# A change to a kernel

A Trainium2 kernel in raw Bass for eight cores. Each change is traced through the code before it is run; then its result is given, and at the end why.

## The inputs

From the reference program:

~~~python
kernel_name = 'mk_prb_d2_jaxref_r8_d1d3a8'
~~~

The reference program's inputs, by name, type and shape, before any split over the cores:

~~~text
L0_attn_x: float32 [4, 1024, 128]
L0_attn_WQ: float32 [128, 128]
L0_attn_WK: float32 [128, 128]
L0_attn_WO: float32 [128, 128]
L0_attn_Winv: float32 [128, 128]
L0_attn_U_b: float32 [128, 64]
L0_attn_V_b: float32 [128, 64]
L0_attn_W_b: float32 [128, 64]
L0_attn_bias_b: float32 [128]
L0_attn_U_t: float32 [128, 64]
L0_attn_V_t: float32 [128, 64]
L0_attn_W_t: float32 [128, 64]
L0_attn_X_t: float32 [128, 64]
L0_attn_bias_t: float32 [128]
L0_attn_alpha_bi: float32 []
L0_attn_alpha_tri: float32 []
L0_ffn_W1: float32 [8, 128, 512]
L0_ffn_b1: float32 [8, 512]
L0_ffn_W2: float32 [8, 256, 128]
L0_ffn_b2: float32 [8, 128]
L0_ffn_Wr: float32 [128, 8]
L0_ffn_br: float32 [8]
L1_attn_c_attn_w: float32 [128, 384]
L1_attn_c_attn_b: float32 [384]
L1_attn_c_proj_w: float32 [128, 128]
L1_attn_c_proj_b: float32 [128]
L1_ffn_w_freq_real: float32 [128, 128]
L1_ffn_w_freq_imag: float32 [128, 128]
L1_ffn_bias: float32 [128]
~~~

## The kernel

This version passes the check below. Parts that the changes do not touch are left out, as marked.

~~~python
from contextlib import ExitStack
import numpy as np
import concourse.bass as bass
from concourse import mybir
F32 = mybir.dt.float32
F32R = mybir.dt.float32r
ALU = mybir.AluOpType
ACT = mybir.ActivationFunctionType
AX = mybir.AxisListType
B, T, D, R = 4, 1024, 128, 64
E, HF = 8, 256
NH, HD = 16, 8
ST = 4
MASK = -10000.0
FAR = -1.0e38
EPS = 1e-5
N_CORES = 8
HALVES = N_CORES // B
P = 128
OWN = T // HALVES
NO = OWN // P
NG = OWN // ST
NTL = NO + 1
TOK = NTL * P
NX = NO + ST
# ... lines 26 to 32 stand in the diff
SCALE = float(np.float32(1) / np.sqrt(np.float32(HD)))
LN1 = (slice(0, 3), slice(3, NX))
KW = 2 * NG + P
HG = 4
GH = NH // HG
KQ = 3 * HD
KM = KQ + 2
KC = TOK + NG
PARTS = ("local", "own", "other")
# ... lines 42 to 45 left out
def columns(pack):
    at, out = 0, {}
# ... lines 48 to 52 left out
    def __init__(self, eng, sem):
        self.eng, self.sem, self.n = eng, sem, 0
    def __call__(self, ins):
        self.n += 1
        ins.then_inc(self.sem, 1)
        self.eng.wait_ge(self.sem, self.n)
# ... lines 59 to 81 stand in the diff
        more = u + 1 < UNITS
        steps += [("A", u + 1, 2)] * more
        steps += [("S", u, 0)]
        steps += [("A", u + 1, 3)] * more
        steps += [("S", u, 1)]
        if u:
            steps += [("P", u - 1, i) for i in range(len(PARTS))] + [("O", u - 1, 0)]
        steps += [("S", u, 2)]
# ... lines 90 to 104 stand in the diff
PIECE = {step[1:]: n for n, step in enumerate(s for s in ALL_STEPS if s[0] == "K")}
DVE_PIECE = PIECE[0, 2]
def fill_banks():
    steps = sum(kind in MISC for kind, _, _ in ALL_STEPS)
# ... lines 109 to 118 stand in the diff
SLOTS = 4
class Walk:
    def run(self, do, steps):
        for step in steps:
            self.step = step
            do(self, *step)
    def fills(self):
        return FILL_OF[self.step]
    def misc(self):
        return FILLS[self.fills()][0]
# ... lines 129 to 132 left out
def build(nc, a, out):
    with ExitStack() as ctx:
        def sb(name, shape, dt=F32):
            return ctx.enter_context(nc.sbuf_tensor(name, shape, dt))
# ... lines 137 to 139 left out
        bank = [banks[:, i, :] for i in range(8)]
# ... lines 141 to 145 left out
        e_ = {k: early[:, v] for k, v in early_at.items()}
        w = {k: pack0[:, v] for k, v in pack0_at.items()}
        w1 = {k: pack1[:, v] for k, v in pack1_at.items()}
        ident = e_["ident"]
        B1 = pack0_at["b1"].start
        b1 = w["b1"].rearrange("p (k e) -> p k e", e=E)
        stats, ln = sb("stats", [P, NX, 6]), sb("ln", [P, 7, NX])
        moments = sb("moments", [P, NX, 2])
# ... lines 154 to 160 stand in the diff
        KE = GH * KC // (2 * HF)
        W1h, W1l = ([W1s[:, (k * KE + e) if e < KE else 2 * KE + k * (E - KE) + e - KE, :] for e in range(E)]
                    for k in range(2))
        UB, UTb = sb("UB", [P, D]), sb("UTb", [R + E + 1, D])
        L, Lh, Ll = sb("L", [P, 6 * R]), sb("Lh", [P, 7 * R], F32R), sb("Ll", [P, 7 * R], F32R)
        zh, zl = sb("zh", [P, TOK], F32R), sb("zl", [P, TOK], F32R)
# ... lines 167 to 173 left out
        sil, actT = sb("sil", [P, 2, CW]), sb("actT", [P, 2, 2, CW])
        identr = sb("identr", [P, P], F32R)
        xn2, xn2T = sb("xn2", [P, NTL, D]), sb("xn2T", [P, TOK])
        xn2h, xn2l = sb("xn2h", [P, TOK], F32R), sb("xn2l", [P, TOK], F32R)
        wreph, wrepl = sb("wreph", [P, 2, NH, 32], F32R), sb("wrepl", [P, 2, NH, 32], F32R)
        wrep = w1["wrep"].rearrange("p (k h e) -> p k h e", k=2, h=NH)
# ... lines 180 to 198 stand in the diff
        free = experts[:, :, :].rearrange("p e n -> p (e n)")
        pT = free[:, 0:8 * 512].rearrange("p (u q) -> p u q", u=8)
        onum = free[:, 8 * 512:9 * 512].rearrange("p (u q) -> p u q", u=2)
        on = free[:, 9 * 512:10 * 512].rearrange("p (t d) -> p t d", t=NO)
        oT = free[:, 10 * 512:11 * 512].rearrange("p (k q) -> p k q", k=PAIRS)
        xo_in, xh_ready, xn2h_ready = sem("xo_in"), sem("xh_ready"), sem("xn2h_ready")
# ... lines 205 to 208 left out
        g_chain, d_chain = sem("g_chain"), sem("d_chain")
        g_const, mask_ready, warm_ready = sem("g_const"), sem("mask_ready"), sem("warm_ready")
        rank_ready, rank_ps, rows_ready, kz_copied = sem("rank_ready"), sem("rank_ps"), sem("rows_ready"), sem("kz_copied")
        shift_ps, shift_sb, shifted = sem("shift_ps"), sem("shift_sb"), sem("shifted")
        twice_ready = sem("twice_ready")
        w_ps, w_used, last_ready = sem("w_ps"), sem("w_used"), sem("last_ready")
# ... lines 215 to 228 left out
        xn2_ready, xn2_ps, xn2T_ready, xn2l_ready = sem("xn2_ready"), sem("xn2_ps"), sem("xn2T_ready"), sem("xn2l_ready")
        wreph_ready, wrepl_ready, identr_ready = sem("wreph_ready"), sem("wrepl_ready"), sem("identr_ready")
        m_ps, m_used = sem("m_ps"), {b: sem(f"m_used{b}") for b in FILLS_OF}
        hp_ready = sem("hp_ready")
        qk_ready, k_rows, kz_clear = sem("qk_ready"), [sem(f"k_rows{g}") for g in range(HG)], sem("kz_clear")
        k0_ready = sem("k0_ready")
        a_ps, a_used, n_hi, n_ready, qm_ready = sem("a_ps"), sem("a_used"), sem("n_hi"), sem("n_ready"), sem("qm_ready")
        v_ready, s_ps, p_ready, p_used = sem("v_ready"), sem("s_ps"), sem("p_ready"), sem("p_used")
        on_ready, rd_ready, on_done = sem("on_ready"), sem("rd_ready"), sem("on_done")
# ... lines 238 to 243 left out
        def strided(lo, hi):
            return slice(TOK + lo // ST, TOK + min(hi, OWN) // ST)
        def every(lo, hi):
            return slice(ST - 1, min(hi, OWN) - lo, ST)
        def converted(piece):
# ... lines 249 to 261 stand in the diff
        def _(sp):
            sp.dma_start(x[:, LN1[0], :], a["x"][:, LN1[0], :]).then_inc(x_in, 16)
            sp.dma_start(early[:, :], a["early"]).then_inc(early_in, 16)
            sp.dma_start(experts[:, 0, 0:2 * HF], a["experts"][0][:, 0:2 * HF]).then_inc(first_in, 16)
            sp.dma_start(x[:, LN1[1], :], a["x"][:, LN1[1], :]).then_inc(xo_in, 16)
            for e in range(E):
                part = slice(0 if e else 2 * HF, 2 * HF + 2 * D)
                sp.dma_start(experts[:, e, part], a["experts"][e][:, part]).then_inc(expert_in[e], 16)
                if e == 1:
                    sp.dma_start(pack0[:, 0:B1], a["pack0"][:, 0:B1]).then_inc(pack0_in, 16)
                if e == 3:
                    sp.dma_start(rcount[:, :], a["rcount"]).then_inc(rcount_in, 16)
            sp.dma_start(pack1[:, :], a["pack1"]).then_inc(pack1_in, 16)
            def layer1(wk, kind, g, i):
                if kind == "K" and wk.piece() == max(PIECE[g, m] for m, v in enumerate(PIECES[g]) if v[0] == "K"):
                    sp.wait_ge(*converted(wk.piece()))
                    if g >= KZ:
# ... lines 279 to 290 stand in the diff
            sp.wait_ge(kz_copied, 2 * 16)
            wk.run(layer1, GAP_STEPS + STEPS)
            for i, part in enumerate((slice(0, 2), slice(2, 3), slice(3, 4))):
                sp.wait_ge(out_ready, i + 1)
                sp.dma_start(out[:, part, :], x[:, part, :]).then_inc(out_done, 16)
            sp.wait_ge(out_done, 3 * 16)
        @block.scalar
        def _(act):
            S = nc.scalar
            def xn2_out(c):
                act.wait_ge(xn2_ps, c + 1)
                S.activation(xn2h[:, cols[c]], bank[X2B[c]][:, 0:width[c]], ACT.Copy).then_inc(xn2h_ready, 1)
            def xn2T_out(c):
                act.wait_ge(xn2l_ready, c + 1)
                S.activation(xn2T[:, cols[c]], bank[X2B[c]][:, 0:width[c]], ACT.Copy).then_inc(xn2T_ready, 1)
            def high(e):
                act.wait_ge(expert_in[e] if e else first_in, 16)
                S.activation(W1h[e], experts[:, e, 0:2 * HF], ACT.Copy).then_inc(w1h_ready, 1)
            def xT_out(c):
                act.wait_ge(xl_ready, c + 1)
                S.activation(xnT[:, cols[c]], bank[6 + c][:, 0:width[c]], ACT.Copy).then_inc(xT_ready, 1)
            def xh_out(c):
                act.wait_ge(xT_ps, c + 1)
                S.activation(xh[:, cols[c]], bank[6 + c][:, 0:width[c]], ACT.Copy).then_inc(xh_ready, 1)
            def layer1(wk, kind, g, i):
                if kind == "K":
# ... lines 317 to 321 left out
                    act.wait_ge(identr_ready, 4)
# ... lines 323 to 325 left out
                    elif side == "Q":
                        S.activation(kt[piece % SLOTS][:, 0:n], o, ACT.Identity, scale=SCALE, bias=bqs[:, g:g + 1])
                    else:
                        S.activation(kt[piece % SLOTS][:, 0:n], o, ACT.Identity, bias=w1["bqk"][:, HG + g:HG + g + 1])
                    k = "QK".index(side)
                    S.activation(hp[piece % SLOTS][:, 0:n], o, ACT.Identity, scale=(lowq[:, :], e_["low"][:, 1:2])[k],
# ... lines 332 to 358 stand in the diff
                    normalised[g] = (w_used, g + 1)
                elif kind == "X":
                    act.wait_ge(turned_ps, 1)
                    S.activation(oT[:, g, 0:P], bank[UB1[0]][:, 0:P], ACT.Copy).then_inc(turned_sb[0], 1)
                elif kind == "U":
                    misc_full(act, wk)
                    S.activation(oT[:, g, :], bank[wk.misc()][:, 0:PW], ACT.Copy).then_inc(m_used[wk.misc()], 1)
# ... lines 366 to 374 left out
            def weights_out():
                act.wait_ge(pack0_in, 16)
                S.activation(bb[:, 0:1], w["bias_b"], ACT.Identity, scale=w["al_bi"], bias=w["bias_b"]).then_inc(bb_ready, 1)
# ... lines 378 to 380 left out
                S.activation(woT[:, :], bank[6][:, 2 * R:2 * R + D], ACT.Copy).then_inc(set1_sb, 1)
                act.wait_ge(bb_ready, 1)
                S.activation(bb[:, 1:2], w["bias_t"], ACT.Identity, scale=w["al_tri"], bias=bb[:, 0:1]).then_inc(bb_ready, 1)
            def others():
                act.wait_ge(ln_ready, 2)
                for t in range(NTL, NX):
                    S.activation(xst[:, t, :], x[:, t, :], ACT.Identity, scale=ln[:, 5, t:t + 1],
                                 bias=ln[:, 6, t:t + 1]).then_inc(xno_ready, 1)
                act.wait_ge(early_in, 16)
                S.activation(identr[:, :], ident, ACT.Copy).then_inc(identr_ready, 1)
            def folded():
# ... lines 392 to 397 left out
                S.activation(b2a[0:1, :], bank[7][0:1, D:2 * D], ACT.Copy).then_inc(set2_sb, 1)
            def z_high(c):
                act.wait_ge(z_ready, 2 * c + 1)
                S.activation(zh[:, cols[c]], z[:, cols[c]], ACT.Copy).then_inc(zh_ready, 1)
            def half_difference():
                act.wait_ge(dif_ready, 1)
                S.activation(gs[:, 3, :], gs[:, 2, :], ACT.Tanh, scale=0.5).then_inc(tanh_ready, 1)
            def routing_out():
# ... lines 406 to 408 left out
                S.activation(w9T[:, 512:TOK], bank[6][R + 32:R + 32 + E + 1, 0:P], ACT.Copy).then_inc(w9T_ready, 1)
            for c in range(2):
                n = width[c]
                for e in range(E):
                    for j in range(2):
# ... lines 414 to 419 left out
                        S.activation(sil[:, u % 2, 0:n], bank[2 * (u % 2)][:, 0:n], ACT.Silu,
                                     bias=b1[:, j, e:e + 1]).then_inc(sil_ready, 1)
# ... lines 422 to 435 left out
                    if e == R_AT[c]:
# ... lines 437 to 439 left out
                        S.activation(sa[:, 0:n], bank[6][:, 0:n], ACT.Copy).then_inc(r_act, 1)
                    if e == R_AT[c] + 1:
                        act.wait_ge(r_ps, c * 5 + 3)
                        S.activation(sc[:, 0:n], bank[6][0:R, 0:n], ACT.Copy).then_inc(r_act, 1)
                        if c == 0:
                            routing_out()
                    if c == 0 and 0 < e < E - 2:
                        high(e + 2)
                    if c == 0 and e in (3, 4):
                        z_high(e - 3)
                    if c == 0 and e == E - 1:
# ... lines 451 to 457 stand in the diff
                        act.wait_ge(identr_ready, 3)
                        S.activation(bl[:, 0, :], bqs[:, :], ACT.Identity, scale=e_["low"][:, 0:1]).then_inc(identr_ready, 1)
                    if c == 1 and e == 1:
# ... lines 461 to 467 stand in the diff
                    if c == 1 and e == LN2_AT + 1:
                        xn2T_out(0)
                        act.wait_ge(shift_ps, 1)
                        S.activation(shift[:, :], bank[7][:, 0:D], ACT.Copy).then_inc(shift_sb, 1)
                    if c == 1 and e == QK_AT:
# ... lines 473 to 476 left out
            S.activation(aT[:, :, :], bank[2][:, 0:2 * D].rearrange("p (k n) -> p k n", k=2), ACT.Copy,
                         scale=1.0 / D).then_inc(g_sb, 1)
            wk.run(layer1, GAP_STEPS[1:2])
            act.wait_ge(g_ps, 2)
            S.activation(G[:, :], bank[2][:, 2 * D:3 * D], ACT.Copy).then_inc(g_sb, 1)
# ... lines 482 to 486 left out
        @block.gpsimd
        def _(pool):
            G_ = nc.gpsimd
            link = Chain(pool, g_chain)
            link(G_.memset(power[:, :], -0.5))
# ... lines 492 to 498 stand in the diff
            def low(e):
                pool.wait_ge(w1h_ready, e + 1)
                G_.tensor_tensor(W1l[e], experts[:, e, 0:2 * HF], W1h[e].bitcast(F32),
                                 ALU.subtract).then_inc(w1l_ready, 1)
            root(LN1[0], 1)
# ... lines 504 to 508 left out
            pool.wait_ge(xno_ready, ST - 1)
            G_.tensor_tensor(gsum[:, 0, :], xst[:, NO, :], xst[:, NO + 1, :], ALU.add)
            link(G_.tensor_tensor(gsum[:, 1, :], xst[:, NO + 2, :], xst[:, NO + 3, :], ALU.add))
            G_.tensor_tensor(gsum[:, 2, :], gsum[:, 0, :], gsum[:, 1, :], ALU.add).then_inc(gsum_ready, 1)
# ... lines 513 to 516 left out
            G_.tensor_tensor(Ll[:, 6 * R:7 * R], w["xt"], Lh[:, 6 * R:7 * R].bitcast(F32), ALU.subtract).then_inc(Ll_ready, 1)
            def z_low(c):
                pool.wait_ge(zh_ready, c + 1)
                G_.tensor_tensor(zl[:, cols[c]], z[:, cols[c]], zh[:, cols[c]].bitcast(F32), ALU.subtract).then_inc(zl_ready, 1)
# ... lines 521 to 525 left out
            def masks_transposed():
# ... lines 527 to 531 left out
                G_.tensor_copy(pick[:, 60:60 + NO], ident[:, NO:2 * NO])
                link(G_.affine_select(out=rank[:, :], in_=rank[:, :], compare_op=ALU.is_ge, fill=MASK,
                                      base=0, pattern=[[-1, 2 * NO], [0, NG // (2 * NO)]], channel_multiplier=1))
                link(G_.affine_select(out=rank[:, :], in_=rank[:, :], compare_op=ALU.not_equal, fill=FAR,
                                      base=0, pattern=[[-1, 2 * NO], [0, NG // (2 * NO)]], channel_multiplier=1))
# ... lines 537 to 545 stand in the diff
                for half in range(2):
                    for k in range(PAIRS):
                        for t in range(2):
# ... lines 549 to 558 stand in the diff
            def masks_global():
                G_.affine_select(out=mask1[:, :, 0:NG], in_=mask1[:, :, 0:NG], compare_op=ALU.is_ge, fill=MASK,
                                 base=-(ST - 1), pattern=[[P, NO], [-ST, NG]], channel_multiplier=1)
                pool.wait_ge(early_in, 16)
                G_.tensor_tensor(mask1[:, :, NG:2 * NG], ones[:, 0:NO * NG].rearrange("p (t k) -> p t k", t=NO),
                                 e_["otherm"].unsqueeze(2).broadcast_to([P, NO, NG]), ALU.mult)
            def masks_local():
# ... lines 566 to 570 left out
                pool.sem_inc(mask_ready, 1)
# ... lines 572 to 581 left out
            root(slice(*CHUNKS[0]), 3)
            def layer1(wk, kind, g, i):
                if kind == "K" and wk.piece() != DVE_PIECE:
                    side, lo, hi = PIECES[g][i]
                    piece, n = wk.piece(), hi - lo
# ... lines 587 to 593 stand in the diff
                    if side == "K" and lo < OWN:
                        at = every(lo, hi)
                        G_.tensor_tensor(ks[:, g % 2, strided(lo, hi)], halves[0][:, at], halves[1][:, at].bitcast(F32),
                                         ALU.subtract)
                    G_.tensor_tensor(dst, halves[0], halves[1].bitcast(F32), ALU.subtract).then_inc(qk_ready, 1)
                elif kind == "Y" and i == 1:
                    pool.wait_ge(shift_sb, 1)
                    pool.wait_ge(m_used[wk.misc()], wk.of_bank() + 1)
# ... lines 602 to 609 left out
        def _(dve):
            link = Chain(dve, d_chain)
# ... lines 612 to 717 left out
            for c, (lo, hi) in enumerate(CHUNKS):
                n = width[c]
                for e in range(E):
# ... lines 721 to 748 left out
                    if c == 0 and e == 4:
                        V.tensor_reduce(twice[:, 0:1], ident[:, ST - 1:P:ST], AX.X, ALU.add).then_inc(twice_ready, 1)
                        dve.wait_ge(twice_ready, 1)
                        V.tensor_scalar(twice[:, 1:2], twice[:, 0:1], 1.0, None, ALU.add).then_inc(twice_ready, 1)
# ... lines 753 to 783 left out
            def layer1(wk, kind, g, i):
                if kind == "K" and wk.piece() == DVE_PIECE:
# ... lines 786 to 795 left out
                    dve.sem_inc(m_used[wk.misc()], 1)
                elif kind == "Y":
                    lo, hi = CHUNKS[0] if i == 0 else (CHUNKS[1][0], NO)
                    misc_full(dve, wk)
                    V.tensor_tensor(x[:, lo:hi, :], x[:, lo:hi, :],
                                    bank[wk.misc()][:, 0:(hi - lo) * D].rearrange("p (t d) -> p t d", d=D),
                                    ALU.add).then_inc(m_used[wk.misc()], 1)
                elif kind == "A":
                    tile, n = 2 * (g % PAIRS) + i // 2, 4 * g + i
                    if n == 0:
                        dve.wait_ge(mask_ready, 3)
                    dve.wait_ge(a_ps, n + 1)
# ... lines 808 to 819 left out
                elif kind == "N":
                    top4 = mx[:, g % 2, :, :]
                    hi, lo = nm[:, g % 2, :, :, KQ], nm[:, g % 2, :, :, KQ + 1]
                    dve.wait_ge(a_used, 2 * GH * (g + 1))
# ... lines 824 to 827 left out
                elif kind == "M":
                    misc_full(dve, wk)
                    if g >= 2:
                        dve.wait_ge(s_ps, SETS * (g - 1))
                    V.tensor_tensor(qm[:, g % 2, :], bank[wk.misc()][:, 0:PW],
                                    qs[:, g // PAIRS, pair(g % PAIRS)].bitcast(F32), ALU.add).then_inc(qm_ready, 1)
                    dve.wait_ge(qm_ready, g + 1)
                    dve.sem_inc(m_used[wk.misc()], 1)
# ... lines 836 to 842 stand in the diff
                    for t in range(2):
                        V.tensor_tensor(on[:, 2 * p + t, heads * GH * HD:(heads + 1) * GH * HD]
                                        .rearrange("p (r e) -> p r e", r=GH), sums[:, t, :, 0:HD],
                                        inv[:, t, :, :].broadcast_to([P, GH, HD]), ALU.mult).then_inc(last_ready, 1)
                elif kind == "X":
                    dve.wait_ge(turned_ps, 2)
                    V.tensor_copy(oT[:, g, P:2 * P], bank[UB1[1]][:, 0:P]).then_inc(turned_sb[1], 1)
                elif kind in "TW":
                    heads, p = g // PAIRS, g % PAIRS
                    if kind == "W":
                        dve.wait_ge(w_ps, g + 1)
# ... lines 854 to 860 stand in the diff
                    dve.wait_ge(rd_ready, g + 1)
                    V.tensor_tensor(on[:, 2 * p:2 * p + 2, heads * GH * HD:(heads + 1) * GH * HD]
                                    .rearrange("p t (r e) -> p t r e", r=GH),
                                    sums[:, :, :, 0:HD], inv.broadcast_to([P, 2, GH, HD]), ALU.mult).then_inc(used, 1)
                elif kind == "F" and g == 1:
                    dve.wait_ge(f_ps, g + i + 1)
                    V.tensor_tensor(x[:, 2 + i, :], x[:, 2 + i, :], bank[FB1[i]][:, 0:D], ALU.add).then_inc(out_ready, 1)
                elif kind == "F":
                    tiles = slice(2 * g, 2 * g + 2)
# ... lines 870 to 883 left out
        def _(pe):
            def mm(o, l, r_, first=True, last=True, **k):
                return pe.matmul(o, l, r_, start=first, stop=last, **k)
# ... lines 887 to 906 left out
            def inverses():
# ... lines 908 to 910 left out
                pe.transpose(bank[6][:, 2 * R:2 * R + D], w["WO"], ident).then_inc(set1_ps, 1)
# ... lines 912 to 925 left out
            def others_sum():
                pe.wait_ge(gsum_ready, 1)
                pe.wait_ge(set2_sb, 1)
                pe.transpose(bank[7][:, 3 * D:4 * D], gsum[:, 2, :], ident).then_inc(gT_ps, 1)
# ... lines 930 to 967 left out
            def layer1(wk, kind, g, i):
                heads, p = g // PAIRS, g % PAIRS
                tiles = [slice(k * P, (k + 1) * P) for k in range(NO)]
                if kind in MISC:
                    if wk.of_bank():
                        pe.wait_ge(m_used[wk.misc()], wk.of_bank())
# ... lines 974 to 976 left out
                if kind == "K":
                    side, lo, hi = PIECES[g][i]
                    k, n = "QK".index(side), hi - lo
                    wh, wl = (v[:, k, GH * g:GH * (g + 1), :].rearrange("p h e -> p (h e)") for v in (wreph, wrepl))
                    chunk = 1 if hi <= 3 * P else 2
                    pe.wait_ge(xn2h_ready, chunk)
                    mm(o[:, 0:n], wh, xn2h[:, lo:hi], True, False)
                    mm(o[:, 0:n], wl, xn2h[:, lo:hi], False, False)
# ... lines 985 to 995 stand in the diff
                    n = 4 * g + i
                    if n == 0:
# ... lines 998 to 1004 stand in the diff
                            pe.wait_ge(*converted(PIECE[heads, m]))
                    if n == 1:
                        pe.wait_ge(g_sb, 2)
                        pe.wait_ge(xn2T_ready, 2)
                    if n >= 2:
# ... lines 1010 to 1012 left out
                    if g == 0:
                        for k, keys in enumerate((slice(TOK, KC), slice(OWN, TOK), tiles[tile])):
                            for m in range(2):
                                r = 2 * (i % 2) + m
                                rows = slice(32 * r, 32 * r + 32)
                                last = mm(bank[AB[n % 2][m]][:, k * P:(k + 1) * P], qs[rows, heads, tiles[tile]],
                                          ks[rows, 0, keys], k == 0, k == 2, skip_group_check=True)
# ... lines 1020 to 1030 stand in the diff
                        last = mm(o[:, tiles[t]], nm[:, g % 2, t, :, :].rearrange("p r e -> p (r e)"), identr[:, :])
# ... lines 1032 to 1038 stand in the diff
                    if n < len(SB):
                        pe.wait_ge(m_used[b], FILLS_OF[b])
                    elif before is None:
                        pe.wait_ge(a_used, 2 * GH * UNITS)
                    else:
# ... lines 1044 to 1064 stand in the diff
                            pe.wait_ge(*v)
                    if i == 0 and g:
                        pe.wait_ge(on_ready, g)
# ... lines 1068 to 1096 stand in the diff
                        pe.wait_ge(g_sb, 2)
                    pe.wait_ge(xn2T_ready, i + 1)
                    for t in range(lo, hi):
                        last = mm(o[:, tiles[t - lo]], xn2T[:, tiles[t]], G[:, :])
                    last.then_inc(m_ps, 1)
                elif kind == "X":
                    for t in range(2):
                        pe.wait_ge(last_ready, t + 1)
                        pe.transpose(bank[UB1[t]][:, 0:P], on[:, 2 * g + t, :], ident).then_inc(turned_ps, 1)
                elif kind == "F" and g == 1:
                    pe.wait_ge(turned_sb[i], 1)
                    mm(bank[FB1[i]][:, 0:D], oT[:, g, tiles[i]], w1["cproj"]).then_inc(f_ps, 1)
                elif kind == "U":
                    pe.wait_ge(*normalised[UNITS - PAIRS + g])
                    for t in range(2):
                        last = pe.transpose(o[:, tiles[t]], on[:, 2 * g + t, :], ident)
                    last.then_inc(m_ps, 1)
                    turned[g] = (m_used[wk.misc()], wk.of_bank() + 1)
                elif kind == "F":
                    pe.wait_ge(*turned[g])
                    pe.wait_ge(a_used, 2 * GH * UNITS)
# ... lines 1118 to 1120 left out
            def project(o, at, high, low):
                mm(o, Lh[:, at:at + 2 * R], high, True, False)
                mm(o, Ll[:, at:at + 2 * R], high, False, False)
                mm(o, Lh[:, at:at + 2 * R], low, False, True).then_inc(r_ps, 1)
            values, normalised, turned, wk = [], {}, {}, Walk()
            for c, (lo, hi) in enumerate(CHUNKS):
                n, xc, zc = width[c], (xh[:, cols[c]], xl[:, cols[c]]), (zh[:, cols[c]], zl[:, cols[c]])
                pe.wait_ge(xh_ready, c + 1)
                for e in range(E):
# ... lines 1130 to 1146 left out
                    if e == R_AT[c] + 1:
                        pe.wait_ge(r_act, c * 2 + 1)
                        project(bank[6][:, 0:n], 2 * R, *xc)
                        if c == 0:
                            pe.wait_ge(w9_ready, 1)
                            for t in range(NTL):
                                row, at = (R, t * P) if t < 4 else (R + 32, 0)
# ... lines 1154 to 1166 left out
                    if c == 1 and e == QK_AT:
                        pe.wait_ge(r_dve, 8)
                        pe.wait_ge(xn2T_ready, 1)
# ... lines 1170 to 1179 left out
                    if c == 1 and e == 0:
# ... lines 1181 to 1184 left out
                        pe.transpose(bank[6][:, P:2 * P], w1["bv"], ident).then_inc(rank_ps, 1)
                    if c == 1 and e == LN2_AT:
                        pe.wait_ge(r_dve, 8)
                        mm(bank[7][:, 0:D], ones[0:2, 0:P], bias2[:, 0:D], True, False)
                        mm(bank[7][:, 0:D], bvT[:, :], w1["cproj"], False, True).then_inc(shift_ps, 1)
# ... lines 1190 to 1208 left out
            pe.wait_ge(identr_ready, 3)
            busy(BUSY, 1)
            wk.run(layer1, STEPS[2:])
def constants(half):
# ... lines 1213 to 1217 left out
    own = 1.0 / (half * OWN + np.arange(1, OWN + 1))
    other = 1.0 / ((1 - half) * OWN + ST * np.arange(1, NG + 1))
# ... lines 1220 to 1228 left out
def kernel(**inputs):
# ... lines 1230 to 1235 left out
    sp = {n[7:]: v for n, v in a.items() if n.startswith("L1_ffn_")}
    def rows(v, n=1):
# ... lines 1238 to 1258 left out
    for core in range(N_CORES):
        b, half = divmod(core, HALVES)
        made = constants(half)
        own, other = (l0["x"][b, h * OWN:(h + 1) * OWN] for h in (half, 1 - half))
        other = other.reshape(NG, ST, D)
        tiles = np.concatenate([own.reshape(NO, P, D).transpose(1, 0, 2), other[:, ST - 1:], other[:, :ST - 1]], 1)
# ... lines 1265 to 1276 left out
    for core in range(N_CORES):
        b, half = divmod(core, HALVES)
        y[b, half * OWN:(half + 1) * OWN] = got.results[core]["out_dram"].transpose(1, 0, 2).reshape(OWN, D)
    return y
~~~

## The check

Each version is built for the chip and then run in the instruction-level simulator with its race detector on. The run must end, and the outputs must be finite and agree with the reference within bounds. A version can fail by a data race, a semaphore race, a deadlock, NaN or inf, wrong values, a read of memory that it has not written, or a refusal by the build. The simulator fills memory that was never written with NaN and refuses most reads of bytes that still belong to an earlier tile. The race detector takes semaphore waits and drains, with what follows from them, as order. Queue order serves between TensorE's matmuls and transposes, except in the row-tile case below; on another engine it does not order a compute instruction's write after an earlier compute instruction's read, whatever the distance. It also counts as data races, when nothing orders them, two engines on one PSUM bank and 32-partition quadrant, reads included; two matmuls from different row tiles of one tiling mode into one bank and quadrant; and two Pool instructions in which different Q7 cores both read or both write the same 16 partitions, the cores being counted from each operand's start partition. A wait on an engine's compute instruction covers its earlier compute instructions. Most reads of SBUF or PSUM bytes last written under another tensor's name are refused, padding included.

## Change 1, to the kernel above

~~~diff
--- before.py
+++ after.py
@@ -26,7 +26,7 @@
 CHUNKS = ((0, 3), (3, 5))
 R_AT = (4, 2)
 WARM = (8, 9, 2)
-BUSY, BESIDE = 4, (0, 0, 2, 2)
+BUSY, BESIDE = 4, (0, 0, 0, 2)
 LN2_AT = 5
 QK_AT = E - 1
 X2B = (6, 3)
@@ -59,23 +59,26 @@
 PAIRS = NO // 2
 UNITS = HG * PAIRS
 PW = 2 * P
-SETS = 2 * len(PARTS)
+BL = 64
+NB = OWN // BL
+SETS = 2 * len(PARTS) - 1
 MID = CHUNKS[0][1] * P
 PIECES = [[("Q", 0, MID), ("K", 0, MID), ("K", MID, TOK), ("Q", MID, OWN)] for _ in range(HG)]
 KZ = 3
 MISC = "VYKMTU"
 MB = 6
-LEAD_MB = (6, 7, 6, 7, 4, 5, 6, 7, 4, 7, 4, 5, 6, 4, 6, 7, 7)
+LEAD_MB = (6, 7, 6, 7, 4, 5, 6, 7, 4, 7, 4, 7, 5, 6, 4, 6, 7, 7)
 AB = ((0, 1), (2, 3))
 SB = (4, 5)
 END_SB = (1, 3, 4, 5)
 UB1, FB1 = (4, 5), (1, 3)
 OB = 7
-V_SLOTS = (((2, 5),), ((5, 6), (0, 2)))
+V_BLOCKS = ((slice(0, 4), slice(1, 5)), (slice(5, 7), slice(6, 8)), (slice(4, NB, 3), slice(0, 6, 5)))
+SW = 16
 EARLY_STEPS = [("K", 0, 0), ("K", 0, 1)]
 GAP_STEPS = [("V", 0, 0), ("K", 1, 0), ("K", 1, 1), ("K", 2, 0), ("K", 3, 0), ("Y", 0, 0)]
 def late_steps():
-    steps = [("K", 0, 2), ("K", 1, 2), ("A", 0, 0), ("A", 0, 1), ("V", 0, 1), ("A", 0, 2), ("K", 0, 3), ("A", 0, 3),
+    steps = [("K", 0, 2), ("K", 1, 2), ("A", 0, 0), ("A", 0, 1), ("V", 0, 1), ("V", 0, 2), ("A", 0, 2), ("K", 0, 3), ("A", 0, 3),
              ("K", 1, 3), ("K", 2, 1), ("N", 0, 0), ("A", 1, 0), ("M", 0, 0), ("K", 2, 3), ("A", 1, 1), ("K", 2, 2)]
     ends = [("K", 3, 1), ("K", 3, 2), ("K", 3, 3), ("Y", 0, 1)]
     for u in range(UNITS - 1):
@@ -90,15 +93,14 @@
         steps += [("N", u + 1, 0), ("M", u + 1, 0)] * more
         steps += [("S", u, 3)]
         steps += [("W", u - 1, 0)] * (u > 0)
-        steps += [("S", u, 4)]
         if u + 2 < UNITS:
-            steps += [("A", u + 2, 0), ("S", u, 5), ("A", u + 2, 1)]
+            steps += [("A", u + 2, 0), ("S", u, 4), ("A", u + 2, 1)]
         else:
-            steps += [("S", u, 5)]
+            steps += [("S", u, 4)]
         steps += ends[u:u + 1]
     u = UNITS - 1
     return steps + [("S", u, 0), ("S", u, 1), ("S", u, 2)] + [("P", u - 1, i) for i in range(len(PARTS))] + \
-        [("O", u - 1, 0), ("S", u, 3), ("S", u, 4), ("S", u, 5), ("T", u - 1, 0), ("P", u, 0), ("P", u, 1), ("U", 0, 0),
+        [("O", u - 1, 0), ("S", u, 3), ("S", u, 4), ("T", u - 1, 0), ("P", u, 0), ("P", u, 1), ("U", 0, 0),
          ("P", u, 2), ("F", 0, 0), ("O", u, 0), ("T", u, 0), ("X", 1, 0), ("F", 1, 0), ("F", 1, 1)]
 STEPS = late_steps()
 ALL_STEPS = EARLY_STEPS + GAP_STEPS + STEPS
@@ -109,10 +111,12 @@
     order = LEAD_MB + (MB,) * (steps - len(LEAD_MB))
     return [(b, order[:n].count(b)) for n, b in enumerate(order)]
 def score_bank(n):
-    k = n - UNITS * SETS + 2 * len(END_SB)
+    k = n - UNITS * SETS + len(END_SB) + len(SB)
     if k < 0:
         return SB[n % len(SB)], n - len(SB)
     return END_SB[k % len(END_SB)], n - len(END_SB) if k >= len(END_SB) - len(SB) else None
+def part_of(n):
+    return len(PARTS) * (n // SETS) + (n % SETS + 1) // 2
 FILLS = fill_banks()
 FILL_OF = {step: n for n, step in enumerate(s for s in ALL_STEPS if s[0] in MISC)}
 FILLS_OF = {b: sum(f[0] == b for f in FILLS) for b in (4, 5, 6, 7)}
@@ -154,7 +158,8 @@
         power, warm = sb("power", [P, NX]), sb("warm", [P, 1])
         xst, gsum = sb("xst", [P, NX, D]), sb("gsum", [P, 3, D])
         ones = sb("ones", [P, 512])
-        xnT, z, zs = sb("xnT", [P, TOK]), sb("z", [P, TOK]), sb("zs", [P, TOK])
+        xnT, zz = sb("xnT", [P, TOK]), sb("zz", [P, 2 * TOK])
+        z, zs = zz[:, 0:TOK], zz[:, TOK:2 * TOK]
         carry = sb("carry", [P, 2])
         xh, xl = sb("xh", [P, TOK], F32R), sb("xl", [P, TOK], F32R)
         W1s = sb("W1s", [P, 2 * E, 2 * HF], F32R)
@@ -180,19 +185,23 @@
         bqs, bl, lowq = sb("bqs", [P, HG]), sb("bl", [P, 2, HG]), sb("lowq", [P, 1])
         aT, G = sb("aT", [P, 2, D]), sb("G", [P, D])
         mask1 = sb("mask1", [P, NO, KW])
-        mloc, mloc_r = sb("mloc", [P, P]), sb("mloc_r", [P, P], F32R)
+        mloc_r = sb("mloc_r", [P, BL], F32R)
         bvT, shift = sb("bvT", [P, P]), sb("shift", [P, D])
-        rank, pick, twice = sb("rank", [P, P]), sb("pick", [P, P]), sb("twice", [P, 2])
-        vall = sb("vaug", [P, (2 + NO) * NH * (HD + 1) + 32 - HD - 1])
-        vaug = vall[:, 0:(2 + NO) * NH * (HD + 1)].rearrange("p (t h e) -> p t h e", t=2 + NO, h=NH)
+        rank, pick, mloc = (zz[:, 2 * TOK - k * P:2 * TOK - (k - 1) * P] for k in (1, 2, 3))
+        twice = sb("twice", [P, 2])
+        vloc = sb("vloc", [P, NB, NH // 2, 2 * SW])
+        vstr = zz[:, 0:NH * 3 * SW].rearrange("p (a c) -> p a c", a=NH)
+        vstr_of = vstr[:, :, :].rearrange("p a (x c) -> p a x c", x=3)[:, :, 0:3:2, :]
         kt23, hp01 = sb("kt", [P, 2, 512]), sb("hp", [P, 2, 512], F32R)
         kt = [xst[:, :, :].rearrange("p (u t) d -> p u (t d)", u=2)[:, u, :] for u in range(2)] + \
              [kt23[:, u, :] for u in range(2)]
         hp = [hp01[:, u, :] for u in range(2)] + [W1s[:, 2 * KE + u, :] for u in range(2)]
         qs, ks, qm = sb("qs", [P, HG, OWN], F32R), sb("ks", [P, 2, KC], F32R), sb("qm", [P, 2, PW], F32R)
-        kz0 = sb("kz", [P, GH, KC], F32R)
-        kz12 = W1s[:, 0:2 * KE, :].rearrange("p e n -> p (e n)").rearrange("p (k r c) -> p k r c", k=2, r=GH)
-        kz = [kz0[:, :, :], kz12[:, 0, :, :], kz12[:, 1, :, :]]
+        kz0 = sb("kz", [P, GH * KC], F32R)
+        kz12 = W1s[:, 0:2 * KE, :].rearrange("p e n -> p (e n)").rearrange("p (k c) -> p k c", k=2)
+        kz = [kz0[:, :], kz12[:, 0, :], kz12[:, 1, :]]
+        k_local = [k[:, 0:GH * OWN].rearrange("p (h b m c) -> p h b m c", b=NB, m=2, c=BL) for k in kz]
+        k_rest = [k[:, GH * OWN:].rearrange("p (r c) -> p r c", r=GH) for k in kz]
         junk, mx = sb("junk", [P, GH, KW]), sb("mx", [P, 2, 2, GH])
         nm = sb("nm", [P, 2, 2, GH, 32], F32R)
         rd = sb("rd", [P, 2, 2 * GH])
@@ -249,13 +258,12 @@
             if piece == DVE_PIECE:
                 return k0_ready, 1
             return qk_ready, piece + (piece < DVE_PIECE)
-        def values_of(tile, h):
-            lo = (tile * NH + h) * (HD + 1)
-            return vall[:, lo:lo + 32]
+        def sums_at(p):
+            return slice(p * PW, p * PW + P)
         def pair(p):
             return slice(p * PW, (p + 1) * PW)
         def other_half(p):
-            return pair(1 - p)
+            return sums_at(1 - p)
         def misc_full(eng, wk):
             eng.wait_ge(m_ps, wk.fills() + 1)
         @block.sync
@@ -279,12 +287,15 @@
                         sp.wait_ge(s_ps, (g - KZ + 1) * PAIRS * SETS)
                     for r in range(GH):
                         rows = slice(32 * r, 32 * r + KM)
-                        sp.dma_start(kz[g % KZ][rows, r, :].bitcast(F32),
-                                     ks[rows, g % 2, :].bitcast(F32)).then_inc(k_rows[g], 16)
+                        sp.dma_start(k_rest[g % KZ][rows, r, :].bitcast(F32),
+                                     ks[rows, g % 2, OWN:KC].bitcast(F32)).then_inc(k_rows[g], 16)
+                        sp.dma_start(k_local[g % KZ][rows, r // 2, :, r % 2, :].bitcast(F32),
+                                     ks[rows, g % 2, 0:OWN].rearrange("p (b c) -> p b c", c=BL).bitcast(F32)
+                                     ).then_inc(k_rows[g], 16)
             wk = Walk()
             sp.wait_ge(rows_ready, 1)
             sp.wait_ge(h_ps, 2 * E + 2 * KE)
-            sp.dma_start(kz[1].bitcast(F32), kz0[:, :, :].bitcast(F32)).then_inc(kz_copied, 16)
+            sp.dma_start(kz[1].bitcast(F32), kz0[:, :].bitcast(F32)).then_inc(kz_copied, 16)
             sp.wait_ge(kz_copied, 16)
             wk.run(layer1, EARLY_STEPS)
             sp.dma_start(kz[2].bitcast(F32), kz[1].bitcast(F32)).then_inc(kz_copied, 16)
@@ -332,27 +343,29 @@
                                  bias=bl[:, k, g:g + 1]).then_inc(hp_ready if piece == DVE_PIECE else m_used[wk.misc()], 1)
                 elif kind == "V":
                     misc_full(act, wk)
-                    at = 0
-                    act.wait_ge(twice_ready, 2)
-                    for lo, hi in V_SLOTS[i]:
-                        n = (hi - lo) * D
-                        last = S.activation(vaug[:, lo:hi, :, 0:HD], bank[wk.misc()][:, at:at + n]
-                                            .rearrange("p (j h e) -> p j h e", h=NH, e=HD), ACT.Identity,
-                                            scale=twice[:, 1:2] if lo else 1.0)
-                        at += n
+                    act.wait_ge(mask_ready, 2)
+                    n = 4 * D if i == 0 else 2 * D
+                    for m, blocks in enumerate(V_BLOCKS[i]):
+                        rows = slice(BL * m, BL * m + BL)
+                        last = S.activation(vloc[rows, blocks, :, SW * m:SW * m + HD], bank[wk.misc()][rows, 0:n]
+                                            .rearrange("p (b a m e) -> p b a m e", a=NH // 2, m=2, e=HD)[:, :, :, m, :],
+                                            ACT.Identity, scale=twice[rows, 1:2])
+                    if i == 1:
+                        last = S.activation(vstr_of[:, :, :, 0:HD], bank[wk.misc()][:, n:n + 2 * D]
+                                            .rearrange("p (a m e) -> p a m e", m=2, e=HD), ACT.Copy)
                     last.then_inc(m_used[wk.misc()], 1)
                 elif kind == "S":
                     n = SETS * g + i
                     act.wait_ge(s_ps, n + 1)
                     if n >= 8:
-                        act.wait_ge(p_used, (n - 8) // 2 + 1)
+                        act.wait_ge(p_used, part_of(n - 8) + 1)
                     S.activation(pT[:, n % 8, :], bank[score_bank(n)[0]], ACT.Exp,
-                                 bias=e_["otherm"] if PARTS[i // 2] == "other" else 0.0).then_inc(p_ready, 1)
+                                 bias=e_["otherm"] if PARTS[(i + 1) // 2] == "other" else 0.0).then_inc(p_ready, 1)
                 elif kind == "O":
                     act.wait_ge(p_used, len(PARTS) * (g + 1))
                     if g >= 2:
                         act.wait_ge(*normalised[g - 2])
-                    S.activation(onum[:, g % 2, :], bank[OB][:, pair(g % PAIRS)], ACT.Copy).then_inc(on_ready, 1)
+                    S.activation(onum[:, g % 2, 0:P], bank[OB][:, sums_at(g % PAIRS)], ACT.Copy).then_inc(on_ready, 1)
                 elif kind == "T":
                     normalised[g] = (m_used[wk.misc()], wk.of_bank() + 1)
                 elif kind == "W":
@@ -451,7 +464,8 @@
                         act.wait_ge(pack1_in, 16)
                         S.activation(wreph[:, :, :, :], wrep, ACT.Copy).then_inc(wreph_ready, 1)
                         act.wait_ge(mask_ready, 1)
-                        S.activation(mloc_r[:, :], mloc[:, :], ACT.Copy).then_inc(identr_ready, 1)
+                        S.activation(mloc_r[0:BL, :], mloc[0:BL, 0:BL], ACT.Copy)
+                        S.activation(mloc_r[BL:P, :], mloc[BL:P, BL:P], ACT.Copy).then_inc(identr_ready, 1)
                         S.activation(lowq[:, :], e_["low"][:, 0:1], ACT.Copy, scale=SCALE)
                         S.activation(bl[:, 1, :], w1["bqk"][:, HG:2 * HG], ACT.Identity, scale=e_["low"][:, 1:2])
                         S.activation(bqs[:, :], w1["bqk"][:, 0:HG], ACT.Copy, scale=SCALE).then_inc(identr_ready, 1)
@@ -461,7 +475,7 @@
                         act.wait_ge(rank_ps, 1)
                         act.wait_ge(kz_clear, 1)
                         for r in range(GH):
-                            S.activation(kz0[:, r, TOK:KC], bank[6][:, 0:P], ACT.Copy)
+                            S.activation(k_rest[0][:, r, P:2 * P], bank[6][:, 0:P], ACT.Copy)
                         S.activation(bvT[:, :], bank[6][:, P:2 * P], ACT.Copy).then_inc(rows_ready, 1)
                     if c == 1 and e == LN2_AT:
                         xn2_out(0)
@@ -492,7 +506,7 @@
             G_.memset(qm[:, :, :].bitcast(F32), 0.0).then_inc(warm_ready, 1)
             G_.memset(ones[:, :], 1.0)
             G_.memset(w9[:, :, 0:1], 1.0).then_inc(g_const, 1)
-            G_.memset(kz0[:, :, :].bitcast(F32), 0.0).then_inc(kz_clear, 1)
+            G_.memset(kz0[:, :].bitcast(F32), 0.0).then_inc(kz_clear, 1)
             def root(t, turn):
                 pool.wait_ge(var_ready, turn)
                 G_.tensor_tensor(ln[:, 2, t], ln[:, 1, t], power[:, t], ALU.pow).then_inc(root_ready, 1)
@@ -537,9 +551,6 @@
                 pool.sem_inc(rank_ready, 1)
                 link(G_.affine_select(out=mloc[:, :], in_=mloc[:, :], compare_op=ALU.is_ge, fill=MASK,
                                       base=0, pattern=[[1, P]], channel_multiplier=-1))
-                for lo, other in ((0, 64), (64, 0)):
-                    last = G_.memset(mloc[lo:lo + 64, other:other + 64], FAR)
-                link(last)
                 pool.sem_inc(mask_ready, 1)
             def clear():
                 link(G_.memset(nm[:, :, :, :, :].bitcast(F32), 0.0))
@@ -549,10 +560,14 @@
                             block = 28 + 2 * t + half
                             last = G_.memset(nm[64 * half:64 * half + 64, k, t, k, block:block + 1].bitcast(F32), 1.0)
                     link(last)
-                G_.memset(vall[:, (2 + NO) * NH * (HD + 1):], 0.0)
-                G_.memset(vaug[:, 0:2, :, HD:HD + 1], 1.0)
+                G_.memset(vloc[:, :, :, :], 0.0)
+                link(G_.memset(vstr[:, :, :], 0.0))
+                link(G_.memset(vstr_of[:, :, :, HD:HD + 1], 1.0))
                 pool.wait_ge(twice_ready, 2)
-                link(G_.tensor_copy(vaug[:, 2:, :, HD], twice[:, 1:2].unsqueeze(2).broadcast_to([P, NO, NH])))
+                for m in range(2):
+                    rows = slice(BL * m, BL * m + BL)
+                    link(G_.tensor_copy(vloc[rows, :, :, SW * m + HD],
+                                        twice[rows, 1:2].unsqueeze(2).broadcast_to([BL, NB, NH // 2])))
                 pool.sem_inc(mask_ready, 1)
             def masks_clear():
                 link(G_.memset(mask1[:, :, :], 0.0))
@@ -587,7 +602,7 @@
                     halves = kt[piece % SLOTS][:, 0:n], hp[piece % SLOTS][:, 0:n]
                     pool.wait_ge(m_used[wk.misc()], wk.of_bank() + 1)
                     if g >= 2 and side == "K":
-                        pool.wait_ge(k_rows[g - 2], 16 * GH)
+                        pool.wait_ge(k_rows[g - 2], 2 * 16 * GH)
                     if g == 2 and side == "K":
                         pool.wait_ge(a_ps, 2 * PAIRS)
                     dst = qs[:, g, lo:hi] if side == "Q" else ks[:, g % 2, lo:hi]
@@ -836,7 +851,7 @@
                 elif kind == "T" and g == UNITS - 1:
                     heads, p = g // PAIRS, g % PAIRS
                     misc_full(dve, wk)
-                    sums = bank[wk.misc()][:, 0:PW].rearrange("p (t r e) -> p t r e", t=2, r=GH)
+                    sums = bank[wk.misc()][:, 0:P].rearrange("p (t r e) -> p t r e", t=2, r=GH)
                     inv = rd[:, g % 2, :].rearrange("p (t r e) -> p t r e", t=2, e=1)
                     V.reciprocal(inv, sums[:, :, :, HD:HD + 1]).then_inc(rd_ready, 1)
                     dve.wait_ge(rd_ready, g + 1)
@@ -854,7 +869,7 @@
                         o, used = bank[OB][:, other_half(p)], w_used
                     else:
                         misc_full(dve, wk)
-                        o, used = bank[wk.misc()][:, 0:PW], m_used[wk.misc()]
+                        o, used = bank[wk.misc()][:, 0:P], m_used[wk.misc()]
                     sums = o.rearrange("p (t r e) -> p t r e", t=2, r=GH)
                     inv = rd[:, g % 2, :].rearrange("p (t r e) -> p t r e", t=2, e=1)
                     V.reciprocal(inv, sums[:, :, :, HD:HD + 1]).then_inc(rd_ready, 1)
@@ -985,11 +1000,17 @@
                     pe.wait_ge(xn2l_ready, chunk)
                     mm(o[:, 0:n], wh, xn2l[:, lo:hi], False, True).then_inc(m_ps, 1)
                 elif kind == "V":
-                    pe.wait_ge(xn2T_ready, i + 1)
-                    rows = [xn2T[:, s] for s in tiles]
-                    rows = rows[0:3] if i == 0 else [rows[3], xn2T[:, ST - 1:OWN:ST], xn2T[:, OWN:TOK]]
-                    for k, row in enumerate(rows):
-                        last = mm(o[:, tiles[k]], row, w1["wv"])
+                    pe.wait_ge(xn2T_ready, 2 if i else 1)
+                    blocks = [range(NB)[b] for b in V_BLOCKS[i]]
+                    for k, (lo, hi) in enumerate(zip(*blocks)):
+                        if hi == lo + 1:
+                            last = mm(o[:, tiles[k]], xn2T[:, lo * BL:lo * BL + P], w1["wv"])
+                        else:
+                            for m, b in enumerate((lo, hi)):
+                                last = mm(o[m * BL:m * BL + BL, tiles[k]], xn2T[:, b * BL:b * BL + BL], w1["wv"])
+                    if i == 1:
+                        for k, row in enumerate((xn2T[:, ST - 1:OWN:ST], xn2T[:, OWN:TOK])):
+                            last = mm(o[:, tiles[2 + k]], row, w1["wv"])
                     last.then_inc(m_ps, 1)
                     values.append((m_used[wk.misc()], wk.of_bank() + 1))
                 elif kind == "A":
@@ -998,7 +1019,7 @@
                         pe.wait_ge(*converted(PIECE[0, 1]))
                         pe.wait_ge(*converted(PIECE[0, 2]))
                     elif n == 2 * PAIRS or n % (4 * PAIRS) == 0:
-                        pe.wait_ge(k_rows[heads], 16 * GH)
+                        pe.wait_ge(k_rows[heads], 2 * 16 * GH)
                     tile = 2 * p + i // 2
                     for m, (side, lo, hi) in enumerate(PIECES[heads]):
                         if i % 2 == 0 and side == "Q" and lo <= tile * P < hi:
@@ -1020,11 +1041,12 @@
                         last.then_inc(a_ps, 1)
                         return
                     two = slice(2 * (i % 2), 2 * (i % 2) + 2)
-                    q, k = qs[:, heads, tiles[2 * p + i // 2]], kz[heads % KZ]
+                    q, k = qs[:, heads, tiles[tile]], k_rest[heads % KZ]
+                    local = k_local[heads % KZ][:, i % 2, 2 * tile:2 * tile + 2, :, :].rearrange("p b m c -> p m b c")
                     first, second = (bank[b].rearrange("p (k r n) -> p k r n", k=2, r=2) for b in AB[n % 2])
-                    mm(first[:, 0, :, :], q, k[:, two, TOK:KC], True, False, skip_group_check=True)
-                    mm(first[:, 1, :, :], q, k[:, two, OWN:TOK], False, True, skip_group_check=True)
-                    mm(second[:, 0, :, :], q, k[:, two, tiles[2 * p + i // 2]]).then_inc(a_ps, 1)
+                    mm(first[:, 0, :, :], q, k[:, two, P:2 * P], True, False, skip_group_check=True)
+                    mm(first[:, 1, :, :], q, k[:, two, 0:P], False, True, skip_group_check=True)
+                    mm(second[:, 0, :, :].rearrange("p m (b c) -> p m b c", b=2), q, local).then_inc(a_ps, 1)
                 elif kind == "M":
                     pe.wait_ge(n_ready, g + 1)
                     for t in range(2):
@@ -1032,7 +1054,7 @@
                     last.then_inc(m_ps, 1)
                 elif kind == "S":
                     n = SETS * g + i
-                    part, two = PARTS[i // 2], (2 * (i % 2), 2 * (i % 2) + 1)
+                    part, two = PARTS[(i + 1) // 2], (2 * ((i + 1) % 2), 2 * ((i + 1) % 2) + 1)
                     if i == 0:
                         pe.wait_ge(qm_ready, g + 1)
                     b, before = score_bank(n)
@@ -1044,21 +1066,22 @@
                         pe.wait_ge(p_ready, before + 1)
                     o, q, k = bank[b], qm[:, g % 2, :], kz[heads % KZ]
                     if part == "local":
-                        for m, r in enumerate(two):
-                            for t in range(2):
-                                mm(o[:, tiles[2 * m + t]], k[:, r, tiles[2 * p + t]], q[:, tiles[t]], m + t == 0, False,
-                                   skip_group_check=True)
-                        last = mm(o.rearrange("p (t k) -> p t k", k=P), identr[:, :],
-                                  mloc_r[:, :].unsqueeze(1).broadcast_to([P, 4, P]), False, True,
+                        for h in range(2):
+                            for m in range(2 * PAIRS):
+                                n_at, b_at = (2 * PAIRS * h + m) * BL, (NB * h + 2 * PAIRS * p + m) * P
+                                mm(o[:, n_at:n_at + BL], k[:, b_at:b_at + P], q[:, m * BL:(m + 1) * BL],
+                                   h + m == 0, False, skip_group_check=True)
+                        last = mm(o.rearrange("p (t k) -> p t k", k=BL), identr[:, :],
+                                  mloc_r[:, :].unsqueeze(1).broadcast_to([P, 512 // BL, BL]), False, True,
                                   skip_group_check=True)
                     else:
-                        keys = slice(TOK, KC) if part == "own" else slice(OWN, TOK)
+                        keys = slice(P, 2 * P) if part == "own" else slice(0, P)
                         for m, r in enumerate(two):
-                            last = mm(o[:, pair(m)], k[:, r, keys], q, m == 0, True, skip_group_check=True)
+                            last = mm(o[:, pair(m)], k_rest[heads % KZ][:, r, keys], q, m == 0, True, skip_group_check=True)
                     last.then_inc(s_ps, 1)
                 elif kind == "P":
                     n = len(PARTS) * g + i
-                    pe.wait_ge(p_ready, 2 * n + 2)
+                    pe.wait_ge(p_ready, SETS * g + 2 * i + 1)
                     if n == 0:
                         pe.wait_ge(m_used[OB], FILLS_OF[OB])
                         for v in values:
@@ -1068,29 +1091,28 @@
                     if i == 0 and 0 < g < UNITS - 1:
                         pe.wait_ge(w_used, g)
                     local = PARTS[i] == "local"
-                    for t in range(2 if local else 1):
-                        for r in range(GH):
-                            rows, h, at = slice(32 * r, 32 * r + 32), GH * heads + r, (r % 2) * PW
-                            probs = pT[:, (2 * n + r // 2) % 8, :]
+                    for m in range(2):
+                        for strip in range(4):
+                            t, h = divmod(strip, 2)
+                            rows, at = slice(32 * strip, 32 * strip + 32), heads * GH // 2 + h
                             if local:
-                                last = mm(bank[OB][rows, tiles[2 * p + t]], values_of(2 + 2 * p + t, h),
-                                          probs[:, at + t * P:at + (t + 1) * P], t == 0, False, skip_group_check=True)
+                                probs, b = pT[:, SETS * g % 8, :], 2 * t + m
+                                n_at = (2 * PAIRS * h + b) * BL
+                                last = mm(bank[OB][rows, p * PW + m * BL:p * PW + (m + 1) * BL],
+                                          vloc[:, 2 * PAIRS * p + b, at, :], probs[:, n_at:n_at + BL],
+                                          m == 0, False, skip_group_check=True)
                             else:
-                                last = mm(bank[OB][rows, pair(p)], values_of(("own", "other").index(PARTS[i]), h),
-                                          probs[:, at:at + PW], False, PARTS[i] == "other", skip_group_check=True)
+                                probs, n_at = pT[:, (SETS * g + 2 * i - 1 + h) % 8, :], m * PW + t * P
+                                last = mm(bank[OB][rows, sums_at(p)], vstr[:, (i - 1) * NH // 2 + at, SW * m:SW * m + 2 * SW],
+                                          probs[:, n_at:n_at + P], False, PARTS[i] == "other", skip_group_check=True)
                     last.then_inc(p_used, 1)
                 elif kind == "T":
                     pe.wait_ge(on_ready, g + 1)
-                    for t in range(2):
-                        last = pe.transpose(o[:, tiles[t]], onum[:, g % 2, tiles[t]], ident)
-                    last.then_inc(m_ps, 1)
+                    pe.transpose(o[:, 0:P], onum[:, g % 2, 0:P], ident).then_inc(m_ps, 1)
                     normalised[g] = (m_used[wk.misc()], wk.of_bank() + 1)
                 elif kind == "W":
                     pe.wait_ge(on_ready, g + 1)
-                    half = bank[OB][:, other_half(p)]
-                    for t in range(2):
-                        last = pe.transpose(half[:, tiles[t]], onum[:, g % 2, tiles[t]], ident)
-                    last.then_inc(w_ps, 1)
+                    pe.transpose(bank[OB][:, other_half(p)], onum[:, g % 2, 0:P], ident).then_inc(w_ps, 1)
                 elif kind == "Y":
                     lo, hi = CHUNKS[0] if i == 0 else (CHUNKS[1][0], NO)
                     if i == 0:
~~~

### Trace

1. Inventory, in diff order.
- BESIDE's third entry goes to 0.
- SETS goes from 6 to 5. LEAD_MB gains a bank 7, V_BLOCKS replaces V_SLOTS, and step V(0,2) is added.
- score_bank's offset changes, and part_of is new.
- z and zs become halves of `zz`; rank, pick, mloc and vstr alias it.
- vloc replaces vaug, and mloc_r shrinks to [P,64].
- kz is flat, with the views k_local and k_rest. The DMAs on k_rows double.
- The ACT steps V, S and O, the mask copies, and the Pool `clear` change.
- The PE steps V, A, S, P, T and W change; DVE reads 128 columns of sums.

2. Sizes. OWN=512, NO=4, TOK=640, NG=128, KC=768, NB=8, UNITS=8. A flat kz has 4*768=3072 columns; k_local takes 2048 = 2*8*2*64, and k_rest has 1024 = 4*256. KE=6, so `kz12` is 6144 = 2*3072. The DMA `ks[rows, g % 2, OWN:KC]` is 256 columns into k_rest, and `0:OWN` is [26,8,64] into `k_local[rows, r // 2, :, r % 2, :]`. Only free dims step, so partitions come from dim 0, as the Trainium skill's SBUF page requires.

3. Do the k_rows waits match? There are eight DMAs of 16 each, 128 in all. Pool waits `2 * 16 * GH` = 128, and so does PE. The full total is awaited, never a partial one. For g=3 SP waits `s_ps` at (3-3+1)*2*5 = 10, the end of unit 1, the last of heads 0; the A matmuls on kz[0] precede it on PE. Consistent.

4. Rank rows: ACT writes `k_rest[0][:, r, P:2 * P]`, which are the strided own keys, old columns TOK:KC. S and A read `slice(P, 2 * P)` for own and `slice(0, P)` for other. The mapping agrees.

5. A, second bank: `local` is [P, m2, b2, c64] and the output `second[:, 0]` is split as m, (b c). Head pair i%2 and blocks 2*tile, 2*tile+1 give 128 keys per head. `tile` is set above that line. Three free dims, 256 columns: legal.

6. Local S: lhsT at (8h+4p+m)*128 is two heads by 64 keys. The row strips of q select each head, since the other strips of kz are zero. Output columns are (4h+m)*64; the last is 7*64+64 = 512, one bank. `start` holds only for h+m==0 and clears the bank's bits on all four quadrants, so the other seven overwrite; the mask matmul then adds to all. mloc keeps column>=row, so both diagonal 64-blocks are causal, and off-diagonal FAR is no longer needed. The two ACT copies stay in their own partitions; identr_ready rises on the second, which covers the first.

7. S numbering: i=0 is local, 1 and 2 own with heads (0,1), (2,3), 3 and 4 other. P waits `SETS * g + 2 * i + 1`: 5g+1, 5g+3, 5g+5. Slots read are 5g and 5g+2i-1+h. Right.

8. Could the eight pT slots deadlock? S(u,2) has n-8 = 5(u-2)+4, so it needs all of P(u-2). S(u,3) needs P(u-1,0) and S(u,4) needs P(u-1,1). Both stand before S(u,2) in the step list, the last unit included. part_of(5)=3, part_of(6)=4, part_of(9)=5: the right parts. No cycle.

9. Score banks: k=n-34. n=34..39 use 1,3,4,5,1,3. n=34 and 35 wait for `a_used` 64; A(7,3) is issued before S(6,1), and DVE needs nothing from S(6,4) for it. n=36 on bank 4 follows n=32 and waits p_ready 35, later than needed; n=38 on bank 1 follows n=34 and waits 37. X on banks 4 and 5 and F on 1 and 3 come through P(7), hence after every Exp. Closed.

10. LEAD_MB: the miscellaneous order gives K(0,2)=4, K(1,2)=7, V(0,1)=4, V(0,2)=7, K(0,3)=5, K(1,3)=6, K(2,1)=4, M=6, K(2,3)=7, K(2,2)=7. The inserted 7 sits on V(0,2); later steps keep their banks. Counts derive from the list, and P's first wait on `FILLS_OF[OB]` includes it.

11. V values. i=0 uses adjacent blocks (0,1)..(3,4), tokens up to 320, inside chunk 0's 384. i=1 uses (5,6),(6,7); i=2 uses (4,0),(7,5). Even heads take rows 0:64 of blocks 0-3, 5, 6, 4, 7; odd heads take rows 64:128 of 1-4, 6, 7, 0, 5. All eight are filled for both. `twice` depends on partition mod 4, which equals token mod 4 in a block. M=64 outputs start at partitions 0 and 64, legal column tiles.

12. Does anything read unwritten vloc or vstr? `clear` zeroes both, chains the ones and the `twice` columns by `link`, then raises mask_ready. ACT waits `mask_ready, 2` before its writes, and PE waits every entry of `values`. The [64:128] copy starts at another core count from the earlier full memset, but each write is linked, so no two Pool writes are unordered.

13. P: strip = 2t+h fills 32 rows. Local is one [128,32] stationary: even head at 0:8 with its denominator at 8, odd at 16:24 with 24. For own and other, vstr columns 0:32 then 16:48 place even then odd, and the zero middle leaves the other half unchanged. Each quadrant's first matmul starts at m=0; m=1 writes other columns with clear bits and overwrites; later parts add. All row tiles are 0, with distinct quadrants per strip.

14. T and W: one transpose of 128x128 gives columns (t, r=2h+m, 16), as `t=2, r=GH` reads. W's half is sums_at(1-p); P(u) waits `w_used`, O waits `p_used`, W waits `on_ready`. Bank 7 accesses stay ordered.

15. Aliasing in zz: vstr is 0:768, mloc 896:1024, pick 1024:1152, rank 1152:1280, mutually disjoint. All share one tensor name. Is z read after the vstr memset? z_low waits zh_ready, and the linked nm memset at the head of `clear` covers earlier Pool reads. The calls of z_low and masks_transposed, and DVE's use of zs, are left out. ACT takes z_high(1) at e=4 and needs mask_ready only at e=7, which permits a safe order but does not prove it.

16. Space: vloc adds 8192 bytes per partition; vaug (3548), rank, pick, mloc (1536) and half of mloc_r (256) go, so about 2.8 KiB net. The total cannot be formed.

17. Weighing: the counts, layouts and flags all agree. The riskiest new access is Pool writing rank, pick, mloc and vstr over zs and z; for vstr the line `link(G_.memset(nm...` after z_low covers it if the calls stand in definition order, and for zs the lines are unseen. The forecast is a pass, with a data race there as the main alternative.

Verdict before the run: it passes the check (chance of passing: 73 in 100).

### Result

The version passed the check. It also gave the right result on a Trainium2 chip.

## Why change 1 passed

A near version failed with a data race:

~~~text
RaceCondition: Serialization hazard (Pool instruction with Q7 core 4 writing SBUF partitions 64-79 then Pool instruction with Q7 core 0 writing SBUF partitions 64-79): the earlier instruction is Pool instruction #46 and engine Pool is only synchronized with Pool instructions through #45 when the current instruction issues; two Q7 cores both reading, or both writing, the same 16 SBUF partitions at the same time can corrupt data and hang the Pool engine (seen on trn2 hardware). Make the Pool engine wait for the earlier instruction's completion before it issues the current one.
Earlier instruction:
[cut]
~~~

From that version to this one:

~~~diff
--- before.py
+++ after.py
@@ -563,11 +563,10 @@
                 G_.memset(vloc[:, :, :, :], 0.0)
                 link(G_.memset(vstr[:, :, :], 0.0))
-                G_.memset(vstr_of[:, :, :, HD:HD + 1], 1.0)
+                link(G_.memset(vstr_of[:, :, :, HD:HD + 1], 1.0))
                 pool.wait_ge(twice_ready, 2)
                 for m in range(2):
                     rows = slice(BL * m, BL * m + BL)
-                    last = G_.tensor_copy(vloc[rows, :, :, SW * m + HD],
-                                          twice[rows, 1:2].unsqueeze(2).broadcast_to([BL, NB, NH // 2]))
-                link(last)
+                    link(G_.tensor_copy(vloc[rows, :, :, SW * m + HD],
+                                        twice[rows, 1:2].unsqueeze(2).broadcast_to([BL, NB, NH // 2])))
                 pool.sem_inc(mask_ready, 1)
             def masks_clear():
~~~

The version holds at the point in `clear` where Pool operands start at different partitions. `link(G_.memset(vstr_of[:, :, :, HD:HD + 1], 1.0))` starts at partition 0, so core 4 writes partitions 64-79. The `tensor_copy` for m=1 starts at partition 64, so core 0 writes 64-79. The bytes differ (`vstr_of` lies in zz, `vloc` is its own tensor), yet the message's rule forbids two cores writing the same 16 partitions at once. Counting the cores from each operand's start partition, as the check does, gives the cores that the message names.

The near version had that ones memset without `link`. Its message names core 4, then core 0, on 64-79, with Pool synchronized only through #45. Likely #45 is the linked vstr zero memset, #46 the ones memset, and the current instruction the m=1 copy. The m=0 copy covers partitions 0-63 only. `pool.wait_ge(twice_ready, 2)` waits on DVE, which has not waited for the ones memset, so it does not order that memset before the copies.

Here `link` increments `g_chain` and makes Pool wait for it before the copies. The link on the m=0 copy would also cover the memset by then, since a wait covers earlier instructions (that link alone: not run). The unlinked vloc memset is covered by the vstr link.

The trace in hindsight. The forecast was right, and step 12 looked at the point that mattered, the differing core count, though step 17 weighed the aliasing in zz as the larger risk.

False in step 12: "each write is linked, so no two Pool writes are unordered". `G_.memset(vloc[:, :, :, :], 0.0)` has no link; the next link covers it only before later writes.

False in step 8: "Both stand before S(u,2) in the step list, the last unit included". In the last unit P(u-1) follows S(u,2) and precedes S(u,3), which still avoids deadlock.

False in step 9: "waits p_ready 35, later than needed" and "waits 37". With `before` 32 and 34, the waits are 33 and 35, exactly what is needed.

Step 15 rested on left-out calls of `z_low` and `masks_transposed` and on unseen zs reads; the run found no race there.

To carry over. When a change adds Pool instructions whose operands start at different partitions, count the Q7 cores from each start, and check that a Pool wait that covers the earlier instruction, or a Pool drain, stands between any two whose different cores both read or both write the same 16 partitions, even if the tensors differ.
